# A change to a kernel

A Trainium2 kernel in raw Bass. Each change is traced through the code before it is run; then its result is given, and at the end why.

## The inputs

From the reference program:

~~~python
kernel_name = 'mk_seq_preln_d1_jaxref_r8_98e748'
_drawn_inputs = setup_inputs
def setup_inputs(seed: int=0):
    np.random.seed(seed)
    _w = jnp.asarray
    def _L0_attn_setup():
        import jax, jax.numpy as jnp
        import numpy as np
        FEATS = 128
        HEAD = 16
        HEAD_DIM = FEATS // HEAD
        EPS = 1e-12
        def _l2norm(t):
            n = jnp.sqrt(jnp.sum(t * t, axis=-1, keepdims=True))
            return t / jnp.maximum(n, EPS)
        key = jax.random.key(seed)
        ks = jax.random.split(key, 10)
        s = 0.02
        inp = {'x': jax.random.normal(ks[0], (4, 256, FEATS), dtype=jnp.float32), 'Wq': jax.random.normal(ks[1], (FEATS, FEATS), dtype=jnp.float32) * s, 'bq': jnp.zeros((FEATS,), dtype=jnp.float32), 'Wk': jax.random.normal(ks[2], (FEATS, FEATS), dtype=jnp.float32) * s, 'bk': jnp.zeros((FEATS,), dtype=jnp.float32), 'Wv': jax.random.normal(ks[3], (FEATS, FEATS), dtype=jnp.float32) * s, 'bv': jnp.zeros((FEATS,), dtype=jnp.float32), 'Wo': jax.random.normal(ks[4], (FEATS, FEATS), dtype=jnp.float32) * s, 'bo': jnp.zeros((FEATS,), dtype=jnp.float32), 'm': jnp.full((HEAD,), 0.5, dtype=jnp.float32)}
        return inp
    _L0_attn_in = _L0_attn_setup()
    def _L0_ffn_setup():
        import jax, jax.numpy as jnp
        import numpy as np
        B, S, H, E, K = (4, 256, 128, 8, 2)
        F = 4 * H
        key = jax.random.key(seed)
        ks = jax.random.split(key, 6)
        s_h = 1.0 / np.sqrt(H)
        s_f = 1.0 / np.sqrt(F)
        return {'x': jax.random.normal(ks[0], (B, S, H), dtype=jnp.float32), 'Wg': jax.random.uniform(ks[1], (E, H), minval=-s_h, maxval=s_h, dtype=jnp.float32), 'w1': jax.random.uniform(ks[2], (E, H, F), minval=-s_h, maxval=s_h, dtype=jnp.float32), 'b1': jax.random.uniform(ks[3], (E, F), minval=-s_h, maxval=s_h, dtype=jnp.float32), 'w2': jax.random.uniform(ks[4], (E, F, H), minval=-s_f, maxval=s_f, dtype=jnp.float32), 'b2': jax.random.uniform(ks[5], (E, H), minval=-s_f, maxval=s_f, dtype=jnp.float32)}
    _L0_ffn_in = _L0_ffn_setup()
    _d = {'L0_attn_x': _L0_attn_in['x'], 'L0_attn_Wq': _L0_attn_in['Wq'], 'L0_attn_bq': _L0_attn_in['bq'], 'L0_attn_Wk': _L0_attn_in['Wk'], 'L0_attn_bk': _L0_attn_in['bk'], 'L0_attn_Wv': _L0_attn_in['Wv'], 'L0_attn_bv': _L0_attn_in['bv'], 'L0_attn_Wo': _L0_attn_in['Wo'], 'L0_attn_bo': _L0_attn_in['bo'], 'L0_attn_m': _L0_attn_in['m'], 'L0_ffn_Wg': _L0_ffn_in['Wg'], 'L0_ffn_w1': _L0_ffn_in['w1'], 'L0_ffn_b1': _L0_ffn_in['b1'], 'L0_ffn_w2': _L0_ffn_in['w2'], 'L0_ffn_b2': _L0_ffn_in['b2']}
    _x0 = _d['L0_attn_x']
    _d['L0_attn_x'] = jax.random.normal(jax.random.fold_in(jax.random.key(seed), 1), (16, 256, 128), dtype=_x0.dtype)
    del _x0
    return _d
def setup_inputs(seed=0):
    import zlib
    import numpy as np
    out = dict(_drawn_inputs(seed))
    spreads = {'L0_attn_bq': (0.0, 0.597),
     'L0_attn_bk': (0.0, 0.298),
     'L0_attn_bv': (0.0, 0.297),
     'L0_attn_bo': (0.0, 0.1),
     'L0_attn_m': (0.5, 0.6)}
    factors = {'L0_attn_Wk': 3.393, 'L0_attn_Wv': 3.557, 'L0_ffn_b1': 8.0, 'L0_ffn_b2': 6.768}
    for name, (base, spread) in spreads.items():
        noise = np.random.default_rng([zlib.crc32(name.encode()), seed]).standard_normal(out[name].shape)
        drawn = base * np.exp(spread * noise) if base else spread * noise
        out[name] = jnp.asarray(drawn.astype(out[name].dtype))
    for name, factor in factors.items():
        out[name] = (out[name] * factor).astype(out[name].dtype)
    return out
~~~

## The kernel

This version passes the check below. Parts that the changes do not touch are left out, as marked.

~~~python
from contextlib import ExitStack
import numpy as np
import concourse.bass as bass
from concourse import mybir
P = 128
F32 = mybir.dt.float32
F32R = mybir.dt.float32r
BF16 = mybir.dt.bfloat16
I32 = mybir.dt.int32
ALU = mybir.AluOpType
ACT = mybir.ActivationFunctionType
AX = mybir.AxisListType.X
LN_EPS = 1e-5
L2_EPS = 1e-12
def moe_block(nc, x, Wq, bq, Wk, bk, Wv, bv, Wo, bo, m, Wg, w1, b1, w2, b2, out, xs, ys):
    NB, S, D = x.shape
    HEADS = m.shape[0]
    HD = D // HEADS
    E, _, F = w1.shape
    FC = F // P
    K = 2
    T = NB * S
    NT = T // P
    G = 4
    NG = NT // G
    BG = G * P // S
    TB = S // P
    REGION = T + P
    ROW = D + 1
    NS = K * NT + E
    ESH = (E - 1).bit_length()
    U = 8
    SENT_OUT = K * T
    assert D == P and NS % U == 0 and NG % 2 == 0 and NG >= 4 and E == NG
    x_v = x.rearrange("b (u p) f -> p (b u) f", p=P)
    out_v = out.rearrange("b (u p) f -> p (b u) f", p=P)
    ys_v = ys.rearrange("(k t p) f -> p k t f", k=K, p=P)
    with ExitStack() as ctx:
        def sb(name, shape, dt=F32):
            return ctx.enter_context(nc.sbuf_tensor(name, shape, dt))
        def pb(name, shape, dt=F32):
            return ctx.enter_context(nc.psum_tensor(name, shape, dt))
        def sem(name):
            return ctx.enter_context(nc.semaphore(name))
        xin = sb("xin", [P, NT, D])
        x2 = sb("x2", [P, NT, D])
        w1s = sb("w1s", [P, E, F])
        w1h = sb("w1h", [P, E, F], F32R)
        w1l = sb("w1l", [P, E, F], F32R)
# ... lines 50 to 62 left out
        ring = sb("ring", [P, E * F])
        b1row = ring[0:1, :].rearrange("p (e f) -> p e f", e=E)
        mcol = sb("mcol", [P, 1])
        ident = sb("ident", [P, P])
        headmask = sb("headmask", [P, P])
# ... lines 68 to 91 left out
        xnT = sb("xnT", [P, G, P])
        sq = sb("sq", [P, G * 2 * HEADS, HD])
        n2 = sb("n2", [P, G * 2 * HEADS])
        nrm = sb("nrm", [P, G * 2 * HEADS])
        rn = n2
        qk = sb("qk", [P, 2, G, 2 * D])
# ... lines 98 to 147 left out
        R = 4
        yback = w1s[:].rearrange("p e f -> p (e f)").rearrange("p (r k g d) -> p r k g d", r=R, k=K, g=G)
        psX = pb("psX", [P, 512])
        psQK = pb("psQK", [P, 1024])
        psQ = pb("psQ", [P, 512])
        psKV = pb("psKV", [P, 512])
        psG = pb("psG", [P, 512])
        psO = pb("psO", [P, 1024])
        psXK, psMT = psKV[:, 0:BG * D], psKV[:, BG * D:2 * BG * D]
        psGM = psG[:, 0:BG * (D + E)].rearrange("p (b f) -> p b f", b=BG)
        psPos = psG[:, 320:320 + G * E].rearrange("p (g e) -> p g e", g=G)
        psCnt = psG[0:1, 384:384 + E]
        psUX = psG[:, 400:400 + G * E].rearrange("p (g e) -> p g e", g=G)
        psO4 = psO[:].rearrange("p (a q) -> p a q", a=2)[:, :, 0:2 * (D + E)].rearrange("p a (b f) -> p a b f", b=2)
        psXT = [psX[:, 0:P], psO[:, 512:512 + P]]
        psH = [psQK[:, 0:F], psQK[:, 512:512 + F]]
        psHT = [psQ, psKV]
        psY = [psO[:, 0:2 * D], psG[:, 0:2 * D]]
        s_xin = [sem(f"s_xin{i}") for i in range(3)]
        s_wa = sem("s_wa")
        s_wb = sem("s_wb")
        s_w2 = sem("s_w2")
        s_b2 = sem("s_b2")
# ... lines 171 to 175 left out
        s_eb = sem("s_eb")
        s_hm = sem("s_hm")
        s_pw = sem("s_pw")
        s_w = sem("s_w")
# ... lines 180 to 190 left out
        s_psX = sem("s_psX")
# ... lines 192 to 200 left out
        s_psXK = sem("s_psXK")
        s_qT = sem("s_qT")
        s_xk = sem("s_xk")
        s_psMT = sem("s_psMT")
# ... lines 205 to 221 left out
        s_free = sem("s_free")
        s_psW = sem("s_psW")
        s_w1 = sem("s_w1")
        s_w1h = sem("s_w1h")
        s_w1l = sem("s_w1l")
# ... lines 227 to 262 left out
        block = ctx.enter_context(nc.Block())
        def after(eng, s, v):
            if not isinstance(v, int) or v > 0:
                eng.wait_ge(s, v)
        def run_groups(eng, step):
            step(0, None, None, None, None, 0)
            step(1, 0, None, None, None, 1)
            step(2, 1, 0, None, None, 0)
            step(3, 2, 1, 0, None, 1)
            with eng.Fori(2, NG // 2) as i:
                for p in range(2):
                    n = i * 2 + p
                    step(n, n - 1, n - 2, n - 3, n - 4, p)
            step(None, NG - 1, NG - 2, NG - 3, NG - 4, 0)
            step(None, None, NG - 1, NG - 2, NG - 3, 1)
            step(None, None, None, NG - 1, NG - 2, 0)
            step(None, None, None, None, NG - 1, 1)
        def run_slots(one, eng, packed=False):
            def round(s0, i):
                e = []
                if packed:
                    v = eng.value_load(epack[0:1, bass.ds(i, 1)], min_val=0, max_val=E ** U - 1)
                    e = [(v >> (ESH * j)) & (E - 1) for j in range(U)]
                for b in range(U):
                    one(s0 + b, b, i, e)
            round(0, 0)
            with eng.Fori(1, NS // U - 1) as i:
                round(i * U, i)
            round(NS - U, NS // U - 1)
        def norm_range(gn, gd):
            n = gn + 1 if gn is not None else gd + 5
            return 0 if gn is not None else G, 2 * G if gd is not None else G, n
        def pads(eng, experts, s):
            eng.wait_ge(s_ptab, 1)
            at = [eng.value_load(ptab[0:1, e:e + 1], min_val=0, max_val=E * REGION - P) for e in experts]
            for r in at:
                eng.dma_start(xs[bass.ds(r, P), :], padrow[:]).then_inc(s, 16)
        def tiles_of(t, g):
            return t[:, bass.ds(g * G, G)]
        @block.sync
        def _(sp):
            sp.dma_start(xin[:, 0:G, :], x_v[:, 0:G, :]).then_inc(s_xin[0], 16)
            sp.dma_start(wqk[:, 0:D], Wq).then_inc(s_wa, 16)
            sp.dma_start(wqk[:, D:2 * D], Wk).then_inc(s_wa, 16)
            sp.dma_start(wv[:], Wv).then_inc(s_wa, 16)
            sp.dma_start(xin[:, G:2 * G, :], x_v[:, G:2 * G, :]).then_inc(s_xin[1], 16)
            sp.dma_start(xin[:, 2 * G:NT, :], x_v[:, 2 * G:NT, :]).then_inc(s_xin[2], 16)
            sp.dma_start(w1s[:], w1.rearrange("e d f -> d e f")).then_inc(s_wb, 16)
            sp.dma_start(w2s[:].rearrange("p e (c d) -> p e c d", c=FC),
                         w2.rearrange("e (c p) d -> p e c d", p=P)).then_inc(s_w2, 16)
            sp.dma_start(b2bc[:], b2.partition_broadcast(P)).then_inc(s_b2, 16)
            sp.wait_ge(s_zero, 2)
            sp.dma_start(xs[E * REGION:E * REGION + P, :], padrow[:]).then_inc(s_pad, 16)
            sp.sem_inc(s_free, 2)
            with sp.Fori(0, NG // 2) as i:
                for p in range(2):
                    sp.wait_ge(s_scat[p], (i + 1) * (16 * G * K))
                    sp.sem_inc(s_free, 1)
            pads(sp, range(E // 2), s_pad)
            sp.wait_ge(s_tab, 1)
            sp.wait_ge(s_pad, 16 * (E // 2 + 1))
            sp.wait_ge(s_pad2, 16 * (E - E // 2))
            def load(s, b, i, e):
                after(sp, s_back[b], 16 * i)
                r = sp.value_load(rtab[0:1, bass.ds(s, 1)], min_val=0, max_val=E * REGION)
                sp.dma_start(xt[:, b, :], xs[bass.ds(r, P), :]).then_inc(s_xt[b], 16)
            run_slots(load, sp)
            for b in range(U):
                sp.wait_ge(s_back[b], 16 * (NS // U))
            for c in range(NG):
                if c >= R:
                    sp.wait_ge(s_o, c - R + 1)
                for k in range(K):
                    sp.dma_start(yback[:, c % R, k], ys_v[:, k, c * G:(c + 1) * G, :]).then_inc(s_yb[c % R], 16)
            sp.wait_ge(s_out, 16 * NG)
        @block.gpsimd
        def _(pool):
# ... lines 340 to 356 left out
            pool.affine_select(out=tri[:], in_=tri[:], compare_op=ALU.is_ge, fill=0.0, base=-1,
                               pattern=[[1, P]], channel_multiplier=-1)
            hm = headmask[:].rearrange("p (h d) -> p h d", h=HEADS)
            pool.affine_select(out=hm, in_=hm, compare_op=ALU.is_ge, fill=0.0, base=0,
                               pattern=[[-HD, HEADS], [0, HD]], channel_multiplier=1).then_inc(s_const, 1)
            pool.wait_ge(s_const, 1)
            pool.affine_select(out=hm, in_=hm, compare_op=ALU.is_ge, fill=0.0, base=HD - 1,
                               pattern=[[HD, HEADS], [0, HD]], channel_multiplier=-1).then_inc(s_const, 1)
            pool.iota(padrow[:, D:ROW].bitcast(I32), pattern=[[0, 1]], base=SENT_OUT,
                      channel_multiplier=0).then_inc(s_zero, 1)
# ... lines 367 to 371 left out
            for c in range(3):
# ... lines 373 to 375 left out
                for q in range(t0, t0 + n, G):
                    pool.tensor_tensor(x2[:, q:q + G, :], xin[:, q:q + G, :],
                                       bobc[:].unsqueeze(1).to_broadcast([P, G, D]), ALU.add).then_inc(s_xb, 1)
            for e in range(E):
                pool.wait_ge(s_w1h, e + 1)
                pool.tensor_tensor(w1l[:, e, :], w1s[:, e, :], w1h[:, e, :].bitcast(F32), ALU.subtract).then_inc(s_w1l, 1)
            for e in range(E):
                pool.wait_ge(s_w2h, e + 1)
# ... lines 384 to 387 left out
            def carry_wait(n):
                after(pool, s_carry, n)
                pool.tensor_tensor(scratch[0:1, 1:2], scratch[0:1, 0:1], scratch[0:1, 0:1], ALU.add).then_inc(s_carry, 1)
            def step(gn, ga, gb, gc, gd, p):
                if gd is not None:
                    pool.wait_ge(s_slot, gd + 1)
                    pool.wait_ge(s_row, gd + 1)
                    carry_wait(gd)
                    for j in range(G):
                        for k in range(K):
                            pool.indirect_dma_start(
                                out=xs, out_offset=bass.IndirectOffsetOnAxis(ap=slot[:, p, j, k:k + 1], axis=0),
                                in_=row[:, p, j, k, :], in_offset=None,
                                bounds_check=xs_bound, oob_is_err=False).then_inc(s_scat[p], 16)
            run_groups(pool, step)
            def put(s, b, i, e):
                pool.wait_ge(s_y, s + 1)
                carry_wait(s + NG)
                pool.indirect_dma_start(
                    out=ys, out_offset=bass.IndirectOffsetOnAxis(ap=xt[:, b, D:ROW].bitcast(I32), axis=0),
                    in_=y[:, b, :], in_offset=None,
                    bounds_check=ys_bound, oob_is_err=False).then_inc(s_back[b], 16)
            run_slots(put, pool)
        @block.tensor
        def _(pe):
            def centred(dst, src, bias):
                mm = pe.matmul(dst, negmean[:], src, start=True, stop=bias is None)
                if bias is not None:
                    mm = pe.matmul(dst, onerow[:], bias, start=False, stop=True)
                return mm
            pe.wait_ge(s_zero, 2)
            pe.wait_ge(s_const, 2)
            pe.wait_ge(s_ea, 16 * 5)
            pe.transpose(psQ[:, 0:E], wgrow[:], ident[0:E, 0:E]).then_inc(s_pw, 1)
            pe.transpose(psX[:, 0:D], wog[:, 0:D], ident[:]).then_inc(s_pw, 1)
            pe.wait_ge(s_wa, 16 * 3)
            centred(psQK[:, 0:2 * D], wqk[:], brow[0:1, 0:2 * D]).then_inc(s_pw, 1)
            centred(psO[:, 0:D], wv[:], brow[0:1, 2 * D:3 * D]).then_inc(s_pw, 1)
            pe.wait_ge(s_ws, 1)
            centred(psG[:, 0:E], wgT[:], None).then_inc(s_pw, 1)
            pe.wait_ge(s_w, 3)
            pe.wait_ge(s_ws, 3)
            pe.matmul(psKV[:, 0:E], woT[:], wgT[:], start=True, stop=True)
            pe.matmul(psKV[:, E:2 * E], borep[:], wgT[:], start=True, stop=True).then_inc(s_pw, 1)
            def step(gn, ga, gb, gc, gd, p):
                if ga is not None:
                    pe.wait_ge(s_xn, ga + 1)
                    after(pe, s_xnT, ga)
                    if isinstance(ga, int) and ga == 0:
                        pe.wait_ge(s_ws, 2)
                    for j in range(G):
                        mm = pe.transpose(psX[:, j * P:(j + 1) * P], xn[:, 1 - p, j, :], ident[:])
                    mm.then_inc(s_psX, 1)
                if gc is not None:
                    pe.wait_ge(s_qT, gc + 1)
                    pe.wait_ge(s_gm, gc + 1)
                    if isinstance(gc, int) and gc == 0:
                        pe.wait_ge(s_w1, E)
                    after(pe, s_x2, gc)
                    for j in range(G):
                        mm = pe.matmul(psO4[:, j // 2, j % 2, :], qT[:, j, :], gm[:, j // TB, :], start=True, stop=True)
                    mm.then_inc(s_psO, 1)
                if gb is not None:
                    pe.wait_ge(s_qk, gb + 1)
                    after(pe, s_mt, gb)
                    if isinstance(gb, int) and gb == 0:
                        pe.wait_ge(s_ws, 5)
                    for b in range(BG):
                        for t in range(TB):
                            mm = pe.matmul(psXK[:, b * D:(b + 1) * D], xn[:, p, b * TB + t, :],
                                           qk[:, p, b * TB + t, D:2 * D], start=t == 0, stop=t == TB - 1)
                    mm.then_inc(s_psXK, 1)
                if gb is not None:
                    after(pe, s_gm, gb)
                elif gd is not None:
                    pe.wait_ge(s_gm, NG)
                if ga is not None:
                    pe.wait_ge(s_xnT, ga + 1)
                    if isinstance(ga, int) and ga == 0:
                        pe.wait_ge(s_w, 3)
                    after(pe, s_ux, ga)
                    for j in range(G):
                        mm = pe.matmul(psUX[:, j, :], xnT[:, j, :], wgT[:], start=True, stop=True)
                    mm.then_inc(s_psU, 1)
                if gd is not None:
                    pe.wait_ge(s_mask, gd + 1)
                    after(pe, s_seen, gd)
                    after(pe, s_pos, gd)
                    pe.matmul(psPos, tri[:], mask[:], start=True, stop=False)
                    for j in range(G - 1):
                        pe.matmul(psPos[:, j + 1:G, :], ones[:], mask[:, j:j + 1, :].to_broadcast([P, G - 1 - j, E]),
                                  start=False, stop=False)
                    pe.matmul(psPos, ones[:], seen[:].unsqueeze(1).to_broadcast([P, G, E]),
                              start=False, stop=True).then_inc(s_psPos, 1)
                if ga is not None:
                    after(pe, s_qk, ga)
                    for j in range(G):
                        mm = pe.matmul(psQK[:, j * 2 * D:(j + 1) * 2 * D], xnT[:, j, :], wqk[:], start=True, stop=True)
                    mm.then_inc(s_psQK, 1)
                if gb is not None:
                    pe.wait_ge(s_xk, gb + 1)
                    pe.matmul(psMT, wv[:], xk[:], start=True, stop=True).then_inc(s_psMT, 1)
                    after(pe, s_qT, gb)
                    for j in range(G):
                        mm = pe.transpose(psQ[:, j * P:(j + 1) * P], qk[:, p, j, 0:D], ident[:])
                    mm.then_inc(s_psQ, 1)
                    pe.wait_ge(s_mt, gb + 1)
                    if ga is not None:
                        pe.wait_ge(s_ux, ga + 1)
                    if gd is not None:
                        pe.wait_ge(s_pos, gd + 1)
                    for b in range(BG):
                        mm = pe.matmul(psGM[:, b, :], mt[:, b * D:(b + 1) * D], wog[:], start=True, stop=True)
                    mm.then_inc(s_psGM, 1)
                if isinstance(gn, int) and gn == 1:
                    pe.wait_ge(s_wb, 32)
                    for e in range(E):
                        after(pe, s_w1, e - 1)
                        centred(psO[:, e % 2 * 512:(e % 2 + 1) * 512], w1s[:, e, :], b1row[0:1, e, :]).then_inc(s_psW, 1)
            run_groups(pe, step)
            pe.wait_ge(s_seen, NG)
            pe.wait_ge(s_pos, NG)
            pe.matmul(psCnt, ones[:, 0:1], seen[:], start=True, stop=True).then_inc(s_cnt, 1)
            pe.wait_ge(s_tab, 1)
            pe.wait_ge(s_w1h, E)
            pe.wait_ge(s_w1l, E)
            pe.wait_ge(s_w2l, E)
            def turn_in(s, b, i):
                q = b % 2
                pe.wait_ge(s_xt[b], (i + 1) * 16)
                after(pe, s_xTl, s - 1)
                pe.transpose(psXT[q], xt[:, b, 0:D], ident[:]).then_inc(s_psXT, 1)
            def up(s, b, e):
                q = b % 2
                pe.wait_ge(s_xTl, s + 1)
                after(pe, s_h, s - 1)
                pe.matmul(psH[q], xTh[:, q, :], w1h[:, bass.ds(e, 1), :], start=True, stop=False)
                pe.matmul(psH[q], xTh[:, q, :], w1l[:, bass.ds(e, 1), :], start=False, stop=False)
                pe.matmul(psH[q], xTl[:, q, :], w1h[:, bass.ds(e, 1), :], start=False, stop=True).then_inc(s_psH, 1)
            def turn_h(s, b):
                q = b % 2
                pe.wait_ge(s_h, s + 1)
                after(pe, s_hTl, s - 1)
                for c in range(FC):
                    mm = pe.transpose(psHT[q][:, c * P:(c + 1) * P], h[:, q, c * P:(c + 1) * P], ident[:])
                mm.then_inc(s_psHT, 1)
            def down(s, b, e):
                q = b % 2
                pe.wait_ge(s_hTl, s + 1)
                after(pe, s_y, s - 1)
                for c in range(FC):
                    at, w = slice(c * P, (c + 1) * P), c * 2 * D
                    pe.matmul(psY[q], hTh[:, q, at], w2hl[:, bass.ds(e, 1), w:w + 2 * D], start=c == 0, stop=False)
                for c in range(FC):
                    at, w = slice(c * P, (c + 1) * P), c * 2 * D
                    mm = pe.matmul(psY[q][:, 0:D], hTl[:, q, at], w2hl[:, bass.ds(e, 1), w:w + D],
                                   start=False, stop=c == FC - 1)
                mm.then_inc(s_psY, 1)
            turn_in(0, 0, 0)
            turn_in(1, 1, 0)
            def expert(s):
                return pe.value_load(etab[0:1, bass.ds(s, 1)], min_val=0, max_val=E - 1)
            late = {}
            def one(s, b, i, e):
                static = isinstance(s, int)
                if static and s == 0:
                    up(0, 0, e[1])
                if not (static and s + 2 >= NS):
                    turn_in(s + 2, (b + 2) % U, i + (b + 2) // U)
                if not (static and s + 1 >= NS):
                    up(s + 1, (b + 1) % U, e[b + 2] if b + 2 < U else late[b + 1])
                turn_h(s, b)
                if not (static and s == 0):
                    down(s - 1, (b - 1) % U, e[b])
                if b in (U - 4, U - 3) and not (static and s + 4 >= NS):
                    late[b + 3] = expert(s + 3)
                if static and s == NS - 1:
                    down(s, b, late[U - 1])
            run_slots(one, pe, True)
        @block.scalar
        def _(act):
            act.dma_start(wgrow[:], Wg).then_inc(s_ea, 16)
            act.dma_start(wog[:, 0:D], Wo).then_inc(s_ea, 16)
            act.dma_start(brow[0:1, 0:D], bq.rearrange("(a f) -> a f", a=1)).then_inc(s_ea, 16)
            act.dma_start(brow[0:1, D:2 * D], bk.rearrange("(a f) -> a f", a=1)).then_inc(s_ea, 16)
            act.dma_start(brow[0:1, 2 * D:3 * D], bv.rearrange("(a f) -> a f", a=1)).then_inc(s_ea, 16)
            act.dma_start(bocol[:], bo.rearrange("(f a) -> f a", a=1)).then_inc(s_bo, 16)
            act.dma_start(bobc[:], bo.partition_broadcast(P)).then_inc(s_bo, 16)
            act.dma_start(mcol[:], m.rearrange("(h a) -> h a", a=1).to_broadcast([HEADS, HD])).then_inc(s_hm, 16)
            act.dma_start(b1row[:], b1.rearrange("e f -> (e f)").rearrange("(a e f) -> a e f", a=1, e=E)).then_inc(s_wb, 16)
            act.wait_ge(s_hm, 16)
            act.activation(mcol[:], mcol[:], ACT.Exp, scale=-1.0).then_inc(s_eb, 1)
            act.wait_ge(s_eb, 3)
            act.activation(mcol[:], mcol[:], ACT.Exp, scale=-float(np.log(S))).then_inc(s_eb, 1)
            def step(gn, ga, gb, gc, gd, p):
                if ga is not None:
                    act.wait_ge(s_psX, ga + 1)
                    act.copy(xnT[:], psX[:].rearrange("p (g t) -> p g t", g=G)).then_inc(s_xnT, 1)
                if gb is not None:
                    act.wait_ge(s_psXK, gb + 1)
                    act.copy(xk[:], psXK).then_inc(s_xk, 1)
                if gn is not None or gd is not None:
                    lo, hi, n = norm_range(gn, gd)
                    act.wait_ge(s_var, n)
                    act.activation(std[:, lo:hi], var[:, lo:hi], ACT.Sqrt, bias=eps[:, 0:1], scale=1.0 / D).then_inc(s_std, 1)
                if ga is not None:
                    act.wait_ge(s_psQK, ga + 1)
                    after(act, s_n2r, ga)
                    act.activation(sq[:].rearrange("p a d -> p (a d)"), psQK[:], ACT.Square).then_inc(s_sq, 1)
                if gb is not None:
                    act.wait_ge(s_psQ, gb + 1)
                    act.copy(qT[:], psQ[:].rearrange("p (g t) -> p g t", g=G)).then_inc(s_qT, 1)
                    act.wait_ge(s_psGM, gb + 1)
                    if gn is not None:
                        act.wait_ge(s_shift, n)
                    act.copy(gm[:], psGM).then_inc(s_gm, 1)
                elif gn is not None:
                    act.wait_ge(s_shift, n)
                if gn is not None:
                    for j in range(G):
                        a = act.activation(xn[:, p, j, :], tiles_of(xin, gn)[:, j, :], ACT.Identity,
                                           bias=shift[:, j:j + 1], scale=rstd[:, j:j + 1])
                    a.then_inc(s_xn, 1)
                if ga is not None:
                    act.wait_ge(s_n2, ga + 1)
                    if gd is not None:
                        act.wait_ge(s_free, gd + 1)
                        act.wait_ge(s_shift, n)
                    act.activation(nrm[:], n2[:], ACT.Sqrt).then_inc(s_nrm, 1)
                elif gd is not None:
                    act.wait_ge(s_free, gd + 1)
                    act.wait_ge(s_shift, n)
                if gd is not None:
                    for j in range(G):
                        a = act.activation(row[:, p, j, :, 0:D], tiles_of(x2, gd)[:, j:j + 1, :].to_broadcast([P, K, D]),
                                           ACT.Identity, bias=shift[:, G + j:G + j + 1], scale=rstd[:, G + j:G + j + 1])
                    a.then_inc(s_row, 1)
                if isinstance(gn, int) and gn == 1:
                    for e in range(E):
                        act.wait_ge(s_w1, e + 1)
                        act.copy(w1h[:, e, :], w1s[:, e, :]).then_inc(s_w1h, 1)
                if isinstance(gn, int) and gn in (2, 3):
                    if gn == 2:
                        act.wait_ge(s_w2, 16)
                    for e in range((gn - 2) * E // 2, (gn - 1) * E // 2):
                        act.copy(w2p[:, e, :, 0, :], w2s[:, e, :].rearrange("p (c d) -> p c d", c=FC)).then_inc(s_w2h, 1)
            run_groups(act, step)
            pads(act, range(E // 2, E), s_pad2)
            act.wait_ge(s_dlog, 1)
            act.activation(dlog[:], dlog[:], ACT.Exp).then_inc(s_elog, 1)
            def turned_in(s, b):
                act.wait_ge(s_psXT, s + 1)
                after(act, s_psH, s - 1)
                act.copy(xTh[:, b % 2, :], psXT[b % 2]).then_inc(s_xTh, 1)
            def high(s, b):
                act.wait_ge(s_psHT, s + 1)
                after(act, s_psY, s - 1)
                act.copy(hTh[:, b % 2], psHT[b % 2][:]).then_inc(s_hTh, 1)
            turned_in(0, 0)
            turned_in(1, 1)
            def one(s, b, i, e):
                act.wait_ge(s_psH, s + 1)
                after(act, s_psHT, s - 1)
                act.activation(h[:, b % 2, :], psH[b % 2], ACT.Gelu).then_inc(s_h, 1)
                if not (isinstance(s, int) and s + 2 >= NS):
                    turned_in(s + 2, b)
                high(s, b)
# ... lines 655 to 668 left out
        def _(dve):
# ... lines 670 to 674 left out
            dve.wait_ge(s_eb, 1)
            dve.tensor_scalar(mcol[:], mcol[:], 1.0, None, ALU.add).then_inc(s_eb, 1)
            dve.wait_ge(s_eb, 2)
            dve.reciprocal(mcol[:], mcol[:]).then_inc(s_eb, 1)
            def weights():
                dve.wait_ge(s_pw, 1)
                dve.tensor_copy(wgT[:], psQ[:, 0:E]).then_inc(s_ws, 1)
                dve.wait_ge(s_pw, 2)
                dve.tensor_copy(woT[:], psX[:, 0:D]).then_inc(s_ws, 1)
                dve.wait_ge(s_bo, 32)
                dve.tensor_copy(borep[:], bocol[:].to_broadcast([P, P])).then_inc(s_ws, 1)
                dve.wait_ge(s_pw, 3)
                dve.tensor_tensor(wqk[:], psQK[:, 0:2 * D], wqk[:], ALU.add).then_inc(s_w, 1)
                dve.wait_ge(s_pw, 4)
                dve.tensor_tensor(wv[:], psO[:, 0:D], wv[:], ALU.add).then_inc(s_w, 1)
                dve.wait_ge(s_pw, 5)
                dve.tensor_tensor(wgT[:], psG[:, 0:E], wgT[:], ALU.add).then_inc(s_w, 1)
                dve.wait_ge(s_pw, 6)
                dve.tensor_copy(wog[:, D:D + E], psKV[:, 0:E]).then_inc(s_ws, 1)
                dve.tensor_copy(bog[:], psKV[:, E:2 * E].unsqueeze(1).to_broadcast([P, G, E])).then_inc(s_ws, 1)
                dve.wait_ge(s_eb, 4)
                dve.wait_ge(s_const, 2)
                dve.tensor_scalar(headmask[:], headmask[:], mcol[:, 0:1], None, ALU.mult).then_inc(s_cf, 1)
                dve.wait_ge(s_cf, 2)
                dve.wait_ge(s_ws, 5)
            def step(gn, ga, gb, gc, gd, p):
                if isinstance(ga, int) and ga == 0:
                    weights()
                normed = gn is not None or gd is not None
                if normed:
                    lo, hi, n = norm_range(gn, gd)
                    if gn is not None:
                        if isinstance(gn, int):
                            dve.wait_ge(s_xin[min(gn, 2)], 16)
                        for j in range(G):
                            b = dve.bn_stats(stats[:, j, :], tiles_of(xin, gn)[:, j, :])
                    if gd is not None:
                        for j in range(G):
# ... lines 713 to 736 left out
                if ga is not None:
                    dve.wait_ge(s_psU, ga + 1)
                    dve.tensor_tensor(ux[:], psUX, tiles_of(stdall, ga).unsqueeze(2).to_broadcast([P, G, E]),
                                      ALU.mult).then_inc(s_ux, 1)
                if normed:
# ... lines 742 to 751 left out
                if gd is not None:
                    dve.tensor_reduce(msum[:], mask[:].rearrange("p g e -> p e g"), AX, ALU.add).then_inc(s_msum, 1)
                    dve.wait_ge(s_pos, gd + 1)
                    dve.tensor_tensor(spos[:], sel[:, p], pos[:].unsqueeze(2).to_broadcast([P, G, K, E]),
                                      ALU.mult).then_inc(s_sp, 1)
                if gc is not None:
# ... lines 758 to 768 left out
                if normed:
                    dve.wait_ge(s_std, n)
                    dve.reciprocal(rstd[:, lo:hi], std[:, lo:hi])
                    dve.scalar_tensor_tensor(out=mms[:, lo:hi], in0=sv[:, lo:hi, 0], scalar=0.5, in1=std[:, lo:hi],
                                             op0=ALU.mult, op1=ALU.subtract).then_inc(s_rstd, 1)
                    if gn is not None:
                        dve.tensor_copy(tiles_of(stdall, gn), std[:, 0:G])
                if gc is not None:
                    dve.wait_ge(s_bf, gc + 1)
                    dve.wait_ge(s_x2, gc + 1)
                    dve.tensor_tensor(sel[:, 1 - p], enum[:], bidxf[:].unsqueeze(3).to_broadcast([P, G, K, E]),
                                      ALU.is_equal).then_inc(s_sel, 1)
                if normed:
                    dve.wait_ge(s_rstd, n)
                    dve.scalar_tensor_tensor(out=shift[:, lo:hi], in0=mms[:, lo:hi], scalar=-1.0, in1=rstd[:, lo:hi],
                                             op0=ALU.mult, op1=ALU.mult).then_inc(s_shift, 1)
                    if gd is not None:
                        dve.tensor_copy(tiles_of(rall, gd), rstd[:, G:2 * G])
                if gc is not None:
                    dve.wait_ge(s_sel, gc + 1)
                    dve.tensor_tensor(mask[:], sel[:, 1 - p, :, 0, :], sel[:, 1 - p, :, 1, :], ALU.add).then_inc(s_mask, 1)
                if ga is not None:
                    dve.wait_ge(s_ux, ga + 1)
                    dve.tensor_tensor(tiles_of(uxall, ga), ux[:], bog[:], ALU.add).then_inc(s_u2, 1)
                if gb is not None:
                    dve.wait_ge(s_psMT, gb + 1)
                    dve.tensor_tensor(mt[:].rearrange("p (b f) -> p b f", b=BG),
                                      psMT.rearrange("p (b f) -> p b f", b=BG),
                                      headmask[:].unsqueeze(1).to_broadcast([P, BG, D]), ALU.mult).then_inc(s_mt, 1)
                if ga is not None:
                    dve.wait_ge(s_sq, ga + 1)
                    dve.tensor_reduce(n2[:], sq[:], AX, ALU.add).then_inc(s_n2r, 1)
                    dve.wait_ge(s_n2r, ga + 1)
                    dve.tensor_scalar(n2[:], n2[:], L2_EPS * L2_EPS, None, ALU.max).then_inc(s_n2, 1)
                    dve.wait_ge(s_u2, ga + 1)
                    dve.wait_ge(s_nrm, ga + 1)
                    dve.reciprocal(rn[:], nrm[:]).then_inc(s_rn, 1)
                    dve.wait_ge(s_rn, ga + 1)
                    dve.tensor_tensor(qk[:, 1 - p].rearrange("p g (h d) -> p (g h) d", d=HD),
                                      psQK[:].rearrange("p (a d) -> p a d", d=HD),
                                      rn[:].unsqueeze(2).to_broadcast([P, G * 2 * HEADS, HD]), ALU.mult).then_inc(s_qk, 1)
                if isinstance(gn, int) and gn == 1:
                    for e in range(E):
                        dve.wait_ge(s_psW, e + 1)
                        dve.tensor_tensor(w1s[:, e, :], psO[:, e % 2 * 512:(e % 2 + 1) * 512], w1s[:, e, :],
                                          ALU.add).then_inc(s_w1, 1)
            run_groups(dve, step)
            links = [0]
            def chain(ins):
                links[0] += 1
                ins.then_inc(s_tb, 1)
                dve.wait_ge(s_tb, links[0])
            dve.wait_ge(s_cnt, 1)
            dve.tensor_tensor(ptab[:], psCnt, regbase[0:1, 0, :], ALU.add).then_inc(s_ptab, 1)
            chain(dve.tensor_scalar(cnti[:], psCnt, float(P - 1), None, ALU.add))
            chain(dve.tensor_scalar(tilesi[:], cnti[:], P.bit_length() - 1, None, ALU.logical_shift_right))
            chain(dve.tensor_copy(tiles[:], tilesi[:]))
            dve.tensor_tensor_scan(tend[:], onee[:], tiles[:], 0.0, ALU.mult, ALU.add)
            chain(dve.tensor_scalar(tinc[:], tiles[:], -float(P), float(REGION), ALU.mult, ALU.add))
            chain(dve.tensor_tensor(past[:], sidx[:].unsqueeze(2).to_broadcast([1, NS, E]),
                                    tend[:].unsqueeze(1).to_broadcast([1, NS, E]), ALU.is_ge))
            dve.tensor_reduce(esum[:], past[:], AX, ALU.add)
            chain(dve.tensor_tensor(pinc[:], past[:], tinc[:].unsqueeze(1).to_broadcast([1, NS, E]), ALU.mult))
            dve.tensor_scalar(etabf[0:1, 1:1 + NS], esum[:], float(E - 1), None, ALU.min)
            chain(dve.tensor_reduce(rsum[:], pinc[:], AX, ALU.add))
            dve.tensor_copy(etab[:], etabf[0:1, 1:1 + NS])
            dve.tensor_tensor(eshift[:], etabf[0:1, 0:NS].rearrange("p (i j) -> p i j", j=U),
                              powers[:].unsqueeze(1).to_broadcast([1, NS // U, U]), ALU.mult)
            chain(dve.scalar_tensor_tensor(out=rsum[:], in0=sidx[:], scalar=float(P), in1=rsum[:],
                                           op0=ALU.mult, op1=ALU.add))
            with nc.allow_low_precision(reason="packed numbers below 2**24, summed in float32"):
                dve.tensor_reduce(epack[:], eshift[:], AX, ALU.add)
            dve.tensor_scalar(rtab[:], rsum[:], float(E * REGION), None, ALU.min).then_inc(s_tab, 1)
            dve.tensor_tensor(dlog[:], bestall[:], bestall[:, :, 0:1].to_broadcast([P, NT, E]),
                              ALU.subtract).then_inc(s_dt, 1)
            dve.wait_ge(s_dt, 1)
            dve.tensor_tensor(dlog[:], dlog[:], rall[:].unsqueeze(2).to_broadcast([P, NT, E]),
                              ALU.mult).then_inc(s_dlog, 1)
            dve.wait_ge(s_elog, 1)
# ... lines 848 to 852 left out
            def turned_in(s, b):
                dve.wait_ge(s_xTh, s + 1)
                dve.tensor_tensor(xTl[:, b % 2, :], psXT[b % 2], xTh[:, b % 2, :].bitcast(F32),
                                  ALU.subtract).then_inc(s_xTl, 1)
            def low(s, b):
                dve.wait_ge(s_hTh, s + 1)
                dve.tensor_tensor(hTl[:, b % 2], psHT[b % 2][:], hTh[:, b % 2].bitcast(F32),
                                  ALU.subtract).then_inc(s_hTl, 1)
            def result(s, b, i, e):
                dve.wait_ge(s_psY, s + 1)
                after(dve, s_back[b], 16 * i)
                dve.tensor_tensor(y[:, b:b + 1, :], psY[b % 2][:, D:2 * D].unsqueeze(1), b2bc[:, bass.ds(e, 1), :],
                                  ALU.add).then_inc(s_yl, 1)
            def result_high(s, b):
                dve.wait_ge(s_yl, s + 1)
                dve.tensor_tensor(y[:, b, :], psY[b % 2][:, 0:D], y[:, b, :], ALU.add).then_inc(s_y, 1)
# ... lines 869 to 872 left out
            def one(s, b, i, e):
                static = isinstance(s, int)
                if not (static and s + 2 >= NS):
                    turned_in(s + 2, b)
                if not (static and s < 2):
                    result_high(s - 2, (b - 2) % U)
                low(s, b)
                if not (static and s == 0):
                    result(s - 1, (b - 1) % U, i if b else i - 1, e[b])
                if static and s == NS - 1:
                    result_high(s - 1, (b - 1) % U)
                    result(s, b, i, dve.value_load(etab[0:1, s:s + 1], min_val=0, max_val=E - 1))
# ... lines 885 to 898 left out
NAMES = ["x", "Wq", "bq", "Wk", "bk", "Wv", "bv", "Wo", "bo", "m"]
FFN = ["Wg", "w1", "b1", "w2", "b2"]
def kernel(**inputs):
# ... lines 902 to 905 left out
    for name in [f"L0_attn_{n}" for n in NAMES] + [f"L0_ffn_{n}" for n in FFN]:
        a = np.ascontiguousarray(inputs[name])
        arrays[f"in_{name}"] = a
        args.append(nc.dram_tensor(f"in_{name}", a.shape, mybir.dt.from_np(a.dtype), kind="ExternalInput").ap())
    nb, s, d = inputs["L0_attn_x"].shape
    e = inputs["L0_ffn_w1"].shape[0]
    args.append(nc.dram_tensor("out", (nb, s, d), F32, kind="ExternalOutput").ap())
    args.append(nc.dram_tensor("xs", (e * (nb * s + P) + P, d + 1), F32).ap())
    args.append(nc.dram_tensor("ys", (2 * nb * s, d), F32).ap())
    moe_block(nc, *args)
    r = run_bass_kernel_spmd(nc, [arrays], core_ids=[0])
    return r.results[0]["out"]
~~~

## The check

Each version is built for the chip and then run in the instruction-level simulator with its race detector on. The run must end, and the outputs must be finite and agree with the reference within bounds. A version can fail by a data race, a semaphore race, a deadlock, NaN or inf, wrong values, a read of memory that it has not written, or a refusal by the build. The simulator fills memory that was never written with NaN and refuses most reads of bytes that still belong to an earlier tile.

## Change 1, to the kernel above

~~~diff
--- before.py
+++ after.py
@@ -292,6 +292,10 @@
         def norm_range(gn, gd):
             n = gn + 1 if gn is not None else gd + 5
             return 0 if gn is not None else G, 2 * G if gd is not None else G, n
+        def prepared(gn):
+            first, banks = {1: (0, [psX, psQ, psO[:, 0:512]]), 2: (3, [psX, psQ, psO[:, 0:512]]),
+                            3: (6, [psX, psQ])}[gn]
+            return [(first + k, bank) for k, bank in enumerate(banks)]
         def pads(eng, experts, s):
             eng.wait_ge(s_ptab, 1)
             at = [eng.value_load(ptab[0:1, e:e + 1], min_val=0, max_val=E * REGION - P) for e in experts]
@@ -306,8 +310,8 @@
             sp.dma_start(wqk[:, D:2 * D], Wk).then_inc(s_wa, 16)
             sp.dma_start(wv[:], Wv).then_inc(s_wa, 16)
             sp.dma_start(xin[:, G:2 * G, :], x_v[:, G:2 * G, :]).then_inc(s_xin[1], 16)
+            sp.dma_start(w1s[:], w1.rearrange("e d f -> d e f")).then_inc(s_wb, 16)
             sp.dma_start(xin[:, 2 * G:NT, :], x_v[:, 2 * G:NT, :]).then_inc(s_xin[2], 16)
-            sp.dma_start(w1s[:], w1.rearrange("e d f -> d e f")).then_inc(s_wb, 16)
             sp.dma_start(w2s[:].rearrange("p e (c d) -> p e c d", c=FC),
                          w2.rearrange("e (c p) d -> p e c d", p=P)).then_inc(s_w2, 16)
             sp.dma_start(b2bc[:], b2.partition_broadcast(P)).then_inc(s_b2, 16)
@@ -435,6 +439,8 @@
                     after(pe, s_xnT, ga)
                     if isinstance(ga, int) and ga == 0:
                         pe.wait_ge(s_ws, 2)
+                    if isinstance(ga, int) and ga in (1, 2, 3):
+                        pe.wait_ge(s_w1, min(3 * ga, E))
                     for j in range(G):
                         mm = pe.transpose(psX[:, j * P:(j + 1) * P], xn[:, 1 - p, j, :], ident[:])
                     mm.then_inc(s_psX, 1)
@@ -442,7 +448,7 @@
                     pe.wait_ge(s_qT, gc + 1)
                     pe.wait_ge(s_gm, gc + 1)
                     if isinstance(gc, int) and gc == 0:
-                        pe.wait_ge(s_w1, E)
+                        pe.wait_ge(s_w1, 6)
                     after(pe, s_x2, gc)
                     for j in range(G):
                         mm = pe.matmul(psO4[:, j // 2, j % 2, :], qT[:, j, :], gm[:, j // TB, :], start=True, stop=True)
@@ -499,11 +505,12 @@
                     for b in range(BG):
                         mm = pe.matmul(psGM[:, b, :], mt[:, b * D:(b + 1) * D], wog[:], start=True, stop=True)
                     mm.then_inc(s_psGM, 1)
-                if isinstance(gn, int) and gn == 1:
+                if isinstance(gn, int) and gn in (1, 2, 3):
                     pe.wait_ge(s_wb, 32)
-                    for e in range(E):
-                        after(pe, s_w1, e - 1)
-                        centred(psO[:, e % 2 * 512:(e % 2 + 1) * 512], w1s[:, e, :], b1row[0:1, e, :]).then_inc(s_psW, 1)
+                    if gb is not None:
+                        pe.wait_ge(s_qT, gb + 1)
+                    for e, bank in prepared(gn):
+                        centred(bank[:], w1s[:, e, :], b1row[0:1, e, :]).then_inc(s_psW, 1)
             run_groups(pe, step)
             pe.wait_ge(s_seen, NG)
             pe.wait_ge(s_pos, NG)
@@ -566,6 +573,7 @@
             run_slots(one, pe, True)
         @block.scalar
         def _(act):
+            act.dma_start(mcol[:], m.rearrange("(h a) -> h a", a=1).to_broadcast([HEADS, HD])).then_inc(s_hm, 16)
             act.dma_start(wgrow[:], Wg).then_inc(s_ea, 16)
             act.dma_start(wog[:, 0:D], Wo).then_inc(s_ea, 16)
             act.dma_start(brow[0:1, 0:D], bq.rearrange("(a f) -> a f", a=1)).then_inc(s_ea, 16)
@@ -573,7 +581,6 @@
             act.dma_start(brow[0:1, 2 * D:3 * D], bv.rearrange("(a f) -> a f", a=1)).then_inc(s_ea, 16)
             act.dma_start(bocol[:], bo.rearrange("(f a) -> f a", a=1)).then_inc(s_bo, 16)
             act.dma_start(bobc[:], bo.partition_broadcast(P)).then_inc(s_bo, 16)
-            act.dma_start(mcol[:], m.rearrange("(h a) -> h a", a=1).to_broadcast([HEADS, HD])).then_inc(s_hm, 16)
             act.dma_start(b1row[:], b1.rearrange("e f -> (e f)").rearrange("(a e f) -> a e f", a=1, e=E)).then_inc(s_wb, 16)
             act.wait_ge(s_hm, 16)
             act.activation(mcol[:], mcol[:], ACT.Exp, scale=-1.0).then_inc(s_eb, 1)
@@ -622,8 +629,8 @@
                         a = act.activation(row[:, p, j, :, 0:D], tiles_of(x2, gd)[:, j:j + 1, :].to_broadcast([P, K, D]),
                                            ACT.Identity, bias=shift[:, G + j:G + j + 1], scale=rstd[:, G + j:G + j + 1])
                     a.then_inc(s_row, 1)
-                if isinstance(gn, int) and gn == 1:
-                    for e in range(E):
+                if isinstance(gn, int) and gn in (1, 2, 3):
+                    for e, bank in prepared(gn):
                         act.wait_ge(s_w1, e + 1)
                         act.copy(w1h[:, e, :], w1s[:, e, :]).then_inc(s_w1h, 1)
                 if isinstance(gn, int) and gn in (2, 3):
@@ -807,10 +814,10 @@
                     dve.tensor_tensor(qk[:, 1 - p].rearrange("p g (h d) -> p (g h) d", d=HD),
                                       psQK[:].rearrange("p (a d) -> p a d", d=HD),
                                       rn[:].unsqueeze(2).to_broadcast([P, G * 2 * HEADS, HD]), ALU.mult).then_inc(s_qk, 1)
-                if isinstance(gn, int) and gn == 1:
-                    for e in range(E):
+                if isinstance(gn, int) and gn in (1, 2, 3):
+                    for e, bank in prepared(gn):
                         dve.wait_ge(s_psW, e + 1)
-                        dve.tensor_tensor(w1s[:, e, :], psO[:, e % 2 * 512:(e % 2 + 1) * 512], w1s[:, e, :],
+                        dve.tensor_tensor(w1s[:, e, :], bank[:], w1s[:, e, :],
                                           ALU.add).then_inc(s_w1, 1)
             run_groups(dve, step)
             links = [0]
~~~

### Trace

1. The hunks in order.
- `prepared(gn)` is new: experts 0,1,2 / 3,4,5 / 6,7 at gn = 1, 2, 3, on banks psX, psQ and the lower half of psO (no psO at gn = 3).
- sync: the w1s load now precedes the third xin load; s_wb and s_xin[2] keep their counts.
- tensor, ga block: an added wait on s_w1 for min(3·ga, E), under `isinstance(ga, int) and ga in (1, 2, 3)`, before the psX transposes.
- tensor, gc block: the s_w1 wait at gc = 0 drops from 8 to 6.
- tensor, end of step: the eight `centred` products on the two psO halves become three batches over `prepared(gn)`, with a wait on s_qT. The `after(pe, s_w1, e - 1)` wait goes.
- scalar: the mcol load is issued first instead of eighth.
- scalar: w1h copies are split over gn = 1, 2, 3.
- vector: the w1s additions are split likewise and read `bank[:]`.

2. Constants: T = 4096, NT = 32, G = 4, NG = 8, E = 8, F = 512. Each prepared bank is [128, 512] fp32, 2 KiB, exactly one bank; `psX` and `psQ` are tensors and `psO[:, 0:512]` is an AP, and `bank[:]` serves both. Expert numbers 0..7 come once each and in order on tensor, scalar and vector, so `s_psW >= e + 1` and `s_w1 >= e + 1` keep their meaning.

3. Input moves. s_wb still receives 16 from w1s and 16 from b1row, and the reader waits for 32, the full total. x2 and bn_stats wait on their s_xin semaphores (gn = 2 on s_xin[2]). s_hm has only the mcol load, waited at 16. Each consumer is tied to its own completion count, so the new order is harmless.

4. gn = 1, ga = 0. Is each bank free before `centred` writes it? psX: the transposes of group 0 were copied by scalar, and the tensor queue passed `pe.wait_ge(s_xnT, ga + 1)`, value 1. psQ: its setup contents were read for wgT, the first s_ws increment, waited at 3. psO: its setup reader is wv, the second s_w increment, waited at 3. All three are free. Vector then makes s_w1 = 3 at the end of its step 1; its earlier waits in that step need only tensor work issued before the batch.

5. gn = 2, ga = 1, gb = 0. The new wait is s_w1 >= 3 before psX is rewritten. The additions of experts 0, 1, 2 have then read psX, psQ and psO. psQ is next written by the gb = 0 transposes, later on the same tensor queue. At the end the batch waits s_qT >= 1 (psQ copied), s_xnT >= 2 was passed (psX copied), and psO is covered by s_w1 >= 3. Experts 3, 4, 5 are safe.

6. gn = 3, ga = 2, gb = 1, gc = 0. The new wait gives s_w1 >= 6. psO4 touches both psO halves; the upper half is no longer used by w1, and the last reader of the lower half is expert 5, covered by `pe.wait_ge(s_w1, 6)`. Lowering 8 to 6 is therefore right, since experts 6 and 7 never use psO. The batch then waits s_qT >= 2, s_xnT >= 3 having been passed, and writes expert 6 into psX and expert 7 into psQ, raising s_psW to 7 and 8.

7. Who reads those two? Vector, at the very end of its step 3: `dve.tensor_tensor(w1s[:, e, :], bank[:], w1s[:, e, :], ...)`, giving s_w1 = 7 and 8. The next tensor write of psX is group 3's transposes, ga = 3. Is the s_w1 >= 8 wait emitted there? ga = 3 is reached by n = 4. The static calls of `run_groups` end at `step(3, 2, 1, 0, None, 1)`, where ga = 2. n = 4 comes from `with eng.Fori(2, NG // 2) as i:` and `n = i * 2 + p`, so ga = n - 1 is a loop expression, not a Python int. The helper `after` separates ints from such values in the same manner. `isinstance(ga, int)` is false, so the ga = 3 case emits nothing; the static calls after the loop have ga = 7 or None.

8. Could another wait order that write? At n = 4 the tensor queue passes `pe.wait_ge(s_xn, ga + 1)`, value 4, and `after(pe, s_xnT, ga)`, value 3. s_xnT = 3 is scalar's copy early in step 3. s_xn = 4 comes from scalar's xn activations in step 3, placed before its w1h copies, so before its waits on s_w1 = 7, 8. Those activations depend on s_shift = 4, which vector raises in the middle of step 3, before the n2, qk and w1s additions. The step-3 waits on s_mt, s_ux and s_qT also rest on vector or scalar work before the additions. Nothing the tensor queue has passed implies that expert 6's addition has read psX.

9. So transposes of xn into psX and the vector read of expert 6 are unordered: same bank, all four quadrants. The Trainium skill's PSUM page says a TensorE write and a VectorE read of one bank and quadrant at once raise a collision and that such accesses need a semaphore guard. In-order tensor issue does not help against vector, which waits only for s_psW = 7 and may lag. Overwritten data would also spoil w1 of expert 6.

10. psQ, expert 7, next written by the gb = 2 transposes at n = 4: is it open too? Before them the tensor queue waits `s_xnT >= ga + 1` = 4. Scalar's fourth xnT copy follows its whole step 3, including `act.wait_ge(s_w1, e + 1)` for e = 7. That closes psQ; it comes too late for psX, whose transposes precede it.

11. Deadlock: pool waits on s_w1h up to 8 before its group work, and scalar reaches 8 at the end of step 3. The visible x2 work is issued before that loop, and scalar's s_free wait begins at gd = 0. No cycle appears in the printed lines. b1row in `ring` is now read until gn = 3; other views of ring are in left-out lines and stay unjudged.

12. Forecast: the first fault is the psX rewrite for group 3 against vector's read of expert 6, missing its wait on every schedule because the condition is never true inside the loop. The race detector should report it. Wrong values would be only a consequence.

Verdict before the run: it fails with a data race (chance of passing: 4 in 100).

### Result

The version failed with a data race.

~~~text
PsumBankConflict: PSUM bank conflict (core 0): DVE READ(psX) and the earlier PE WRITE(psX) both use PSUM bank 0, partitions 0-31, and nothing orders them: the earlier instruction is PE instruction #91 and engine DVE is only synchronized with PE instructions through #85.
Prior Instruction I-1028 :  PE Matmult out=[dt.float32@psX_set+384:[[512, 128], [1, 128]]] in=[dt.float32@ident_set:[[128, 128], [1, 128]], dt.float32@xn_set+896:[[1024, 128], [1, 128]]] start_tensor_calc=True stop_tensor_calc=True is_transpose=True tile_size=(128, 128) tile_position=(0, 0)  update:S[s_psX]++1
Current Instruction I-3655 : DVE TensorTensor wait:S[s_psW]>=7 out=[dt.float32@w1s_set+3072:[[4096, 128], [1, 512]]] in=[dt.float32@psX_set:[[512, 128], [1, 512]], dt.float32@w1s_set+3072:[[4096, 128], [1, 512]]] op=AluOpType.add  update:S[s_w1]++1
~~~

## Trying a fix

Steps 7 to 9 found this fault. The DVE read waits s_psW>=7 and uses w1s_set+3072 = 6·512, so expert 6; the PE write to psX_set+384 reads xn_set+896 = 512+384, so j=3 with p=0: group 3's last transpose at n=4.

~~~diff
--- before.py
+++ after.py
@@ -440,6 +440,5 @@
                     if isinstance(ga, int) and ga == 0:
                         pe.wait_ge(s_ws, 2)
-                    if isinstance(ga, int) and ga in (1, 2, 3):
-                        pe.wait_ge(s_w1, min(3 * ga, E))
+                    after(pe, s_w1, 3 * ga if isinstance(ga, int) and ga < 3 else E)
                     for j in range(G):
                         mm = pe.transpose(psX[:, j * P:(j + 1) * P], xn[:, 1 - p, j, :], ident[:])
~~~

The wait for 8 is now emitted inside the loop, so group 3's transposes follow the reads of experts 6 and 7; ga = 1 and 2 keep 3 and 6, and ga = 0 emits none. s_w1 reaches 8 from step-3 work that needs nothing of tensor's step 4, so no cycle appears, and later waits are already met. The remaining risk is an unprinted view of ring overwriting b1row before gn = 3 reads it. Chance of passing: 90 in 100.

The patched version passed the check.

The run confirms that a wait for 8 before group 3's transposes removes the race and deadlocks nothing; the patched version was not run on a chip. The patch cures the fault and keeps the three batches. It gives up one overlap: psX needs only 7, so the transposes also wait for expert 7's addition, which reads psQ. The forecast's risk about `ring` rested on left-out lines; the check found no fault there.

## Why change 1 failed

The deciding rule is on the Trainium skill's PSUM page: TensorE and another engine must be kept apart by a semaphore on one bank and quadrant. Before the change these products used only psO, and `pe.wait_ge(s_w1, E)` stood before psO4 in a static step. By that page a chip could be harmed too: an overlap raises a collision and mostly gives wrong reads, and an early transpose overwrites the product (not run).

The trace in hindsight. The forecast was right. Steps 7 and 8 decided it, and both hold: the guard emits nothing for ga = 3, and no other wait covers the pair. Step 3's claim that the x2 work waits on its s_xin semaphores rests partly on left-out pool lines, and step 11 leaves `ring` open for the same reason. The later pass settles, for the check only, that the moved loads, the lowered wait of 6 and the longer use of b1row raise no fault. It does not test step 10 on its own, since the patched version's wait for all eight additions also covers psQ.

To carry over. When a wait guarded by `isinstance(..., int)` must protect the first use after the static steps, list which values those steps really take; if the use falls in the first loop trip and the value there is not a Python int, the guarded wait is never emitted there. Unless another wait already orders the use, as the wait on s_xnT does for psQ in step 10, it must be placed before the loop or emitted for loop values too.
